# A change to a kernel

A Trainium2 kernel in raw Bass. Each change is traced through the code before it is run; then its result is given, and at the end why.

## The inputs

From the reference program:

~~~python
kernel_name = 'mk_flamingo_gated_d1_seqx_r4_f1c723'
~~~

The reference program's inputs, by name, type and shape:

~~~text
x: float32 [4, 512, 512]
ctx_1024: float32 [4, 512, 256]
g_xattn: float32 [1]
g_ffn: float32 [1]
L0_xattn_Wq: float32 [128, 256]
L0_xattn_bq: float32 [128]
L0_xattn_Wk: float32 [128, 256]
L0_xattn_bk: float32 [128]
L0_ffn_gate_w: float32 [64, 512]
L0_ffn_w_gate: float32 [64, 512, 352]
L0_ffn_w_up: float32 [64, 512, 352]
L0_ffn_w_down: float32 [64, 352, 512]
L0_ffn_sh_gate: float32 [704, 512]
L0_ffn_sh_up: float32 [704, 512]
L0_ffn_sh_down: float32 [512, 704]
~~~

## The kernel

This version passes the check below. Parts that the changes do not touch are left out, as marked.

~~~python
import concourse.bass as bass
from concourse import mybir
from contextlib import ExitStack
P = 128
B, L, H, C, D = 4, 512, 512, 256, 128
T = B * L
E, F, TOPK, CAP = 64, 352, 6, 128
NT = T // P
NTB = L // P
FSH = 2 * F
ROW = H + E
GU = 4 * F
WALL = 2 * GU + 3 * H
ROWS = T + P
EPS = 1e-5
FP = mybir.dt.float32
FR = mybir.dt.float32r
I32 = mybir.dt.int32
ALU = mybir.AluOpType
ACT = mybir.ActivationFunctionType
AX = mybir.AxisListType
BF = mybir.dt.bfloat16
HF = mybir.dt.float16
SLOTS = E * CAP
NOSLOT = 2 * SLOTS
RING = 6
FOUND = -2.0e38
ABSENT = 3.0e38
FKS = [128, 128, F - 256]
EARLY = [0, 4, 8, 12, 13, 14]
LOOPED = 6
LISTS = 2
NXG = 4
NOB = 4
UNITS = {"G": slice(0, GU), "U": slice(GU, 2 * GU), "D": slice(2 * GU, WALL)}
PIECES = {"G": [(P, 0, GU)], "U": [(P, GU, 2 * GU)],
          "D": [(P, 2 * GU, 2 * GU + 2 * H), (FKS[2], 2 * GU + 2 * H, WALL)]}
def plan_jobs():
    jobs = [("s", t, h) for t in EARLY for h in range(2)]
    lead = len(jobs)
    rest = [("s", t, h) for t in range(NT) if t not in EARLY for h in range(2)]
    n = len(rest)
    for e in range(E):
        jobs.append(("e", e, 0))
        if rest and (e + 1) * n // (E - 8) > n - len(rest):
            jobs.append(rest.pop(0))
    assert not rest
    return jobs, lead
class Plan:
    def __init__(self):
        self.jobs, self.lead = plan_jobs()
        jobs = self.jobs
        self.job_of = {j[1]: n for n, j in enumerate(jobs) if j[0] == "e"}
# ... lines 54 to 60 left out
        self.out_no, k = {}, 0
# ... lines 62 to 66 left out
        self._results()
        self.lists_at = self.lead - LISTS
        self._units()
        self._fetches()
    def _results(self):
        late = [n for n in self.out_no if n >= self.lead and self.jobs[n][0] == "s"]
        assert len(late) % 2 == 0
        self.kept = {a: b for a, b in zip(late[0::2], late[1::2])}
        self.pair = {b: a for a, b in self.kept.items()}
        ring = [n for n in self.out_no if n >= LOOPED and n not in self.kept]
        self.ring_no = {n: i for i, n in enumerate(ring)}
        self.before = {b: a for b, a in zip(ring[NOB:], ring)}
        self.before.update({b: a for b, a in zip(late[2::2], late[0::2])})
        self.started, self.added, k = {}, {}, 0
        for n in self.out_no:
            if n in self.kept:
                continue
            self.started[n] = k
            k += 2 if n in self.pair else 1
            self.added[n] = k
            if n in self.pair:
                self.added[self.pair[n]] = k
        assert k == self.outs
    def place(self, n):
        kind, k, _ = self.jobs[n]
        if n < self.lead:
            return (0, 1, 2)[k - (NT - NTB)] if k >= NT - NTB else None
        return k % 2 if kind == "e" else 2
    def x_no(self, n):
        return EARLY.index(self.jobs[n][1]) + 1 if n < self.lead else len(EARLY) + self.src_no[n] + 1
    def _units(self):
        up_, down_ = [(e, u) for e in range(E) for u in ("G", "U")], [(e, "D") for e in range(E)]
        def may(unit, n, behind):
            e, u = unit
            if e < 2:
                return n >= LOOPED if e == 0 else n > self.lists_at
            return self.job_of[e - 2] + (1 if u == "D" else -behind) <= n - 1
        def due(unit):
            return self.job_of[unit[0]] + (unit[1] == "D")
# ... lines 106 to 135 left out
    def turns(self, n):
        s = self.src_no[n + 1] if self.lead <= n + 1 < len(self.jobs) else None
        return s if s is not None and self.first_use[s] == n + 1 else None
    def wset(self, n):
        j = self.jobs[n]
        return j[2] if j[0] == "s" else 2 + j[1]
def build(nc, x, xtr, ctxt, gx, gf, wq, bq, wk, bk, gw, wg, wu, wd, sg, su, sd, cst, y, rows):
    ctx = ExitStack()
    plan = Plan()
    jobs, NJ = plan.jobs, len(plan.jobs)
    def sb(stack, name, shape, dt=FP):
        return stack.enter_context(nc.sbuf_tensor(name, shape, dt))
    def sem(name):
        return ctx.enter_context(nc.semaphore(name))
    ident = sb(ctx, "ident", [P, P])[:, :]
    SWH = [sb(ctx, f"SWH{s}", [P, WALL], FR) for s in range(2)]
    SWL = [sb(ctx, f"SWL{s}", [P, WALL], FR) for s in range(2)]
    with ExitStack() as split:
        RA = [sb(split, f"RA{s}", [P, WALL]) for s in range(2)]
    with ExitStack() as early:
        xrh = sb(early, "xrh", [P, 512], FR)
        xrl = sb(early, "xrl", [P, 512], FR)
        l2T = [sb(early, f"l2T{i}", [P, 512]) for i in range(2)]
        sge = sb(early, "sge", [P, F])
        hge = sb(early, "hge", [P, 384])
        hEh = sb(early, "hEh", [P, 384], FR)
        hEl = sb(early, "hEl", [P, 384], FR)
        obe = sb(early, "obe", [P, H])
    RW = [sb(ctx, f"RW{s}", [P, WALL]) for s in range(2)]
    idx = sb(ctx, "idx", [P, E], I32)
    wc = sb(ctx, "wc", [P, NXG])
    tg2 = sb(ctx, "tg2", [P, 4])
    tgx, tgf = tg2[:, 2:3], tg2[:, 3:4]
    PS = [ctx.enter_context(nc.psum_tensor(f"PS{i}", [P, 512], FP)) for i in range(8)]
    actx = ExitStack()
    xs0 = sb(actx, "xs0", [P, NTB, H])
    cx1 = sb(actx, "cx1", [P, 2, L])
    wqs = sb(actx, "wqs", [P, 2, D])
    wks = sb(actx, "wks", [P, 2, D])
    QT = sb(actx, "QT", [P, L])
    KT = sb(actx, "KT", [P, L])
# ... lines 177 to 184 left out
    r2 = sb(actx, "r2", [P, RING, ROW])
# ... lines 186 to 191 left out
    spare, tok1 = cs[:, 2 * P + E:2 * P + E + 1], cs[:, 2 * P + E + 1:]
# ... lines 193 to 207 left out
    key = sb(actx, "key", [P, 3, E])
    li = sb(actx, "li", [P, 2, E])
    acc_of = lambda tile: li[:, tile % 2, :]
    xt = sb(actx, "xt", [P, 4, L])
    actx.close()
    WH, WL = [None, None], [None, None]
    XG = [sb(ctx, f"XG{i}", [P, ROW]) for i in range(NXG)]
# ... lines 215 to 225 left out
    def mixed(b, i):
        return (i,) if b < B - 1 else ((0, 1), (2,), (3,), ())[i]
    def mix_bank(b, i):
        return 4 if i % 2 == 0 or 0 < b < B - 1 else 6 if b == 0 else 2
    def energy_bank(b, m):
        return 2 if b else (2, 4, 6, 7)[m]
    def turn_order(b):
        return (0, 1, 2, 3) if b < 2 else (2, 0, 1, 3)
    def turn_no(b, m):
        return 4 * b + turn_order(b).index(m) + 1
    def turn_bank(b, m):
        return (0, 1, 2, 4)[m]
    f32 = lambda ap: ap.bitcast(FP)
    def dest(w):
        return (SWH[w], SWL[w]) if w < 2 else (WH[w % 2], WL[w % 2])
    def raw_of(w):
        return RA[w] if w < 2 else RW[1 - w % 2]
    def x_of(n):
        if n < LOOPED:
            return xrh, xrl
        return xTh[plan.place(n)], xTl[plan.place(n)]
    def x_of_tile(tile):
        if tile >= NT - NTB:
            return XG[tile - (NT - NTB)][:, 0:512]
        return l2T[tile % 2][:, :]
    def split_of_tile(tile):
        if tile >= NT - NTB:
            return xTh[tile - (NT - NTB)], xTl[tile - (NT - NTB)]
        return xrh, xrl
    def h_of(n):
        return (sge, hge, hEh, hEl) if n < LOOPED else (sgl, hg, hTh, hTl)
    def out_of(n):
        if n < LOOPED:
            return obe
        return kept if n in plan.kept else ob[plan.ring_no[n] % NOB]
    def banks_of(n):
        return (5, 3) if n < LOOPED else (2 + 2 * (n % 2), 3 + 2 * (n % 2))
    in_x = [sem(f"in_x{i}") for i in range(2)]
    in_ctx = [sem(f"in_ctx{i}") for i in range(2)]
    in_xt = sem("in_xt")
    in_w, in_cst, in_g, in_gw = (sem(f"in_{n}") for n in ("w", "cst", "g", "gw"))
    raw = {(u, i): sem(f"raw{u}{i}") for u in "GUD" for i in range(2)}
    out_z = sem("out_z")
    out_x = [sem(f"out_x{i}") for i in range(2)]
    out_row = [sem(f"out_row{i}") for i in range(RING)]
    xg = [sem(f"xg{i}") for i in range(NXG)]
    xh = [sem(f"xh{i}") for i in range(NXG)]
    acc = sem("acc")
    pe_pj, pe_en, pe_ta, pe_xm, pe_t2, pe_lg, pe_ps, pe_li, pe_tg, pe_gu, pe_th, pe_dn = (
        sem(f"pe_{n}") for n in ("pj", "en", "ta", "xm", "t2", "lg", "ps", "li", "tg", "gu", "th", "dn"))
    (act_tg, act_lT, act_qk, act_ex, act_at, act_AT, act_xc, act_n2, act_l2, act_lg, act_oe, act_sc, act_wh, act_xT, act_si,
     act_hT, act_wc, act_ob) = (sem(f"act_{n}") for n in ("tg", "lT", "qk", "ex", "at", "AT", "xc", "n2", "l2", "lg", "oe", "sc",
                                                  "wh", "xT", "si", "hT", "wc", "ob"))
    (dve_z, dve_c, dve_st1, dve_st2, dve_mv1, dve_mv2, dve_rs, dve_mx, dve_rc, dve_AT, dve_x2, dve_v8, dve_nm,
     dve_mr, dve_mk, dve_pk, dve_key, dve_k8, dve_di, dve_ci, dve_ex, dve_oc, dve_list, dve_rr, dve_ix, dve_sw, dve_wl, dve_xT, dve_hg, dve_hT,
     dve_pad, dve_gt) = (sem(f"dve_{n}") for n in (
         "z", "c", "st1", "st2", "mv1", "mv2", "rs", "mx", "rc", "AT", "x2", "v8", "nm", "mr", "mk", "pk",
         "key", "k8", "di", "ci", "ex", "oc", "list", "rr", "ix", "sw", "wl", "xT", "hg", "hT", "pad", "gt"))
# ... lines 284 to 287 left out
    def raw_in(w, u):
        return (32 if u == "D" else 16) * (w // 2 + 1)
    def high_no(w, u):
        return 3 * w + "GUD".index(u) + 1 if w < 2 else 7 + plan.unit_no[w - 2, u]
    def low_dve(w, u):
        return plan.unit_no[w - 2, u] + 1
    low_dve_early = {(0, "U"): 1, (1, "G"): 2, (1, "U"): 3}
    low_pool_early = {(0, "G"): 1, (0, "D"): 2, (1, "D"): 3}
    def low_pool(w, u):
        return low_pool_early[w, u]
    def wait_low(g, w, u):
        if (w, u) in low_dve_early:
            g.wait_ge(dve_sw, low_dve_early[w, u])
        elif w >= 2:
            g.wait_ge(dve_wl, low_dve(w, u))
        if (w, u) in low_pool_early:
            g.wait_ge(pool_wl, low_pool(w, u))
    def wait_first(g, b):
        if b < 2:
            g.wait_ge(pool_rs1, 9 * (b + 1))
        else:
            g.wait_ge(pool_rsb, 9 * (b - 1))
    def wait_second(g, b):
        if b == 0:
            g.wait_ge(pool_rs2, 8)
        elif b < B - 1:
            g.wait_ge(pool_rsb, 9 * b)
        else:
            g.wait_ge(dve_rs, 13)
    def wait_row(g, tile):
        g.wait_ge(out_row[tile % RING], 16 * (tile // RING + 1))
    def wait_fetched(g, s):
        kind = plan.srcs[s][0]
        count = sum(plan.srcs[r][0] == kind for r in range(s % NXG, s + 1, NXG))
        g.wait_ge((xg if kind == "e" else xh)[s % NXG], 16 * count)
    def wait_x(g, tile):
        g.wait_ge(act_l2, tile + 1)
        if tile in EARLY:
            g.wait_ge(dve_xT, EARLY.index(tile) + 1)
    def wait_turned(g, s):
        g.wait_ge(pe_tg, s + 1)
        g.wait_ge(act_xT, len(EARLY) + s + 1)
    def over_raw(g, w):
        g.wait_ge(act_wh, 3 * w + 3)
        g.wait_ge(dve_sw, 2 * w + 1)
        g.wait_ge(pool_wl, w + 2)
    def over_early(g):
        g.wait_ge(pe_lg, NT - NTB)
        g.wait_ge(pe_dn, LOOPED)
        g.wait_ge(acc, 16 * (LOOPED // 2))
    def over_small(g):
        g.wait_ge(pe_ta, 4 * B)
        g.wait_ge(pe_en, 4 * B)
        g.wait_ge(pe_pj, 2 * B)
        g.wait_ge(out_z, 32)
    def over_x(g):
        g.wait_ge(act_n2, 4 * (B - 1))
        g.wait_ge(out_x[0], 32)
    def over_first(g):
        g.wait_ge(pe_xm, 4 * B)
        g.wait_ge(act_n2, 4 * B)
        g.wait_ge(out_x[1], 32)
    def over_second(g):
        g.wait_ge(pe_lg, NT)
        g.wait_ge(pe_ps, NT)
        g.wait_ge(pool_sc, NT)
        for i in range(RING):
            wait_row(g, NT - 1 - i)
        g.wait_ge(in_gw, 16)
        g.wait_ge(in_cst, 32)
        g.wait_ge(pe_li, NT)
        g.wait_ge(pool_lT, 4 * B)
        g.wait_ge(dve_ix, 2)
    def sync(sp):
        def load_x(b):
            if b >= 2:
                sp.wait_ge(act_n2, 4 * (b - 1))
                sp.wait_ge(out_x[b % 2], 16)
            sp.dma_start(xs[b % 2][:, :, :], x[b].rearrange("(i p) n -> p i n", p=P)).then_inc(in_x[b % 2], 16)
        def load_xt(b):
            if b:
                sp.wait_ge(pool_lT, 4 * b)
            sp.dma_start(xt[:, :, :], xtr[b].rearrange("(c p) l -> p c l", p=P)).then_inc(in_xt, 16)
        def load_ctx(b):
            if b >= 2:
                sp.wait_ge(pe_pj, 2 * (b - 1))
            sp.dma_start(cxs[b % 2][:, :, :], ctxt[b].rearrange("(k p) n -> p k n", p=P)).then_inc(in_ctx[b % 2], 16)
        def load_raw(w, u):
            t = raw_of(w)
            if w >= 4:
                wait_low(sp, w - 2, u)
            elif w >= 2 and u == "G":
                if w == 2:
                    over_raw(sp, 1)
                else:
                    over_early(sp)
            if w < 2:
                cols = slice(w * F, (w + 1) * F)
                g_, u_, d_ = sg[:, cols], su[:, cols], sd[w * F:(w + 1) * F, :]
            else:
                g_, u_, d_ = wg[w - 2], wu[w - 2], wd[w - 2]
            s = raw[u, w % 2]
            if u in "GU":
                src = (g_ if u == "G" else u_).rearrange("(p k) f -> p k f", k=4)
                sp.dma_start(t[:, UNITS[u]].rearrange("p (k f) -> p k f", k=4), src).then_inc(s, 16)
            else:
                o = 2 * GU
                sp.dma_start(t[:, o:o + 2 * H], d_[0:256, :].rearrange("(p k) n -> p (k n)", k=2)).then_inc(s, 16)
                sp.dma_start(t[0:FKS[2], o + 2 * H:o + 3 * H], d_[256:F, :]).then_inc(s, 16)
        def store_x(b):
            sp.wait_ge(dve_x2, 4 * b + 4)
            sp.dma_start(y[b * L:(b + 1) * L, :].rearrange("(i p) n -> p i n", p=P),
                         xs[b % 2][:, :, :]).then_inc(out_x[b % 2], 16)
        def store_row(tile):
            sp.wait_ge(pool_sc, tile + 1)
            sp.dma_start(rows[tile * P:(tile + 1) * P, :], r2[:, tile % RING, :]).then_inc(out_row[tile % RING], 16)
        load_ctx(0)
        sp.dma_start(wqs[:, :, :], wq.rearrange("(k p) d -> p k d", p=P)).then_inc(in_w, 16)
        sp.dma_start(wks[:, :, :], wk.rearrange("(k p) d -> p k d", p=P)).then_inc(in_w, 16)
        sp.dma_start(bqk[:, 0:1], bq).then_inc(in_w, 16)
        sp.dma_start(bqk[:, 1:2], bk).then_inc(in_w, 16)
        load_xt(0)
        load_ctx(1)
        load_x(0)
        load_raw(0, "G")
        load_x(1)
        sp.wait_ge(dve_z, 1)
        sp.dma_start(y[T:ROWS, :], r2[:, RING - 1, 0:H]).then_inc(out_z, 16)
        sp.dma_start(rows[T:ROWS, :], r2[:, RING - 1, :]).then_inc(out_z, 16)
        for w, u in ((0, "U"), (0, "D")):
            load_raw(w, u)
        load_xt(1)
        for w, u in ((1, "G"), (1, "U"), (1, "D")):
            load_raw(w, u)
        for b in range(B):
            if b + 2 < B:
                load_ctx(b + 2)
            if b >= 2:
# ... lines 426 to 448 left out
    def tensor(pe):
        def project(b, k):
            if k == 0:
                pe.wait_ge(in_ctx[b % 2], 16 * (b // 2 + 1))
                pe.wait_ge(in_w, 64)
            if b == 3:
                pe.wait_ge(dve_hg, 2)
            elif b:
                pe.wait_ge(act_qk, 2 * (b - 1) + k + 1)
            w = (wqs, wks)[k]
            for c in range(2):
                t = pe.matmul(PS[(5, 3)[k]][:, :], w[:, c, :], cxs[b % 2][:, c, :], start=(c == 0), stop=(c == 1))
            t.then_inc(pe_pj, 1)
        def energy(b, m):
            pe.wait_ge(act_qk, 2 * b + 2)
            if b:
                pe.wait_ge(act_ex, 4 * b + m)
            pe.matmul(PS[energy_bank(b, m)][:, :], QT[:, m * P:(m + 1) * P], KT[:, :], start=True, stop=True).then_inc(pe_en, 1)
        def transpose_at(b, m):
            pe.wait_ge(act_at, 4 * b + m + 1)
            if m == 0 and b >= 2:
                wait_x(pe, 4 * (b - 1) - 1)
            elif m == 2 and b:
                pe.wait_ge(act_ex, 4 * b + 4)
            elif m == 3 and b:
                pe.wait_ge(dve_x2, 4 * b)
            for c in range(4):
                t = pe.transpose(PS[turn_bank(b, m)][:, c * P:(c + 1) * P], At[:, m, c * P:(c + 1) * P], ident)
            t.then_inc(pe_ta, 1)
# ... lines 478 to 501 left out
        def route_transpose(b, i):
            tile = 4 * b + i
            pe.wait_ge(act_n2, tile + 1)
            if tile:
                wait_x(pe, tile - 1)
            for c in range(4):
                t = pe.transpose(PS[0][:, c * P:(c + 1) * P], r2[:, tile % RING, c * P:(c + 1) * P], ident)
            t.then_inc(pe_t2, 1)
        def route_logits(b, i):
            tile = 4 * b + i
            pe.wait_ge(act_l2, tile + 1)
            if tile:
                pe.wait_ge(dve_key, tile)
            else:
                pe.wait_ge(in_gw, 16)
            if tile >= 2:
                pe.wait_ge(dve_list, tile - 1)
            for c in range(4):
                t = pe.matmul(logits, x_of_tile(tile)[:, c * P:(c + 1) * P], gws[:, c, :], start=(c == 0), stop=(c == 3))
            t.then_inc(pe_lg, 1)
        def route_slots(b, i):
            tile = 4 * b + i
            j = tile % 2
            pe.wait_ge(dve_mk, tile + 1)
            if tile:
                pe.wait_ge(pool_run, tile)
            else:
                pe.wait_ge(dve_c, 3)
            pe.matmul(places, tri[:, :], mk[:, j, :], start=True, stop=False)
            pe.matmul(places, ones[:, :], run[:, tile % 4, :], start=False, stop=True).then_inc(pe_ps, 1)
        def enlist(b, i, read):
            tile = 4 * b + i
            pe.wait_ge(dve_oc, tile + 1)
            pe.wait_ge(act_oe, tile + 1)
            pe.wait_ge(act_lg, read)
            if tile:
                pe.wait_ge(dve_list, tile)
            for k in range(TOPK):
                t = pe.matmul(lists, oc[:, k, :], oe[:, k, :], start=(k == 0), stop=(k == TOPK - 1))
            t.then_inc(pe_li, 1)
        def x_transposes(s):
            wait_fetched(pe, s)
            pe.wait_ge(dve_xT, len(EARLY) + s)
            if s == 0:
                wait_x(pe, NT - 1)
            for c in range(4):
                t = pe.transpose(PS[0][:, c * P:(c + 1) * P], XG[s % NXG][:, c * P:(c + 1) * P], ident)
            t.then_inc(pe_tg, 1)
# ... lines 550 to 597 left out
        def h_transposes(n):
            hg_ = h_of(n)[1]
            pe.wait_ge(dve_hg, n + 1)
            if n == 0 or n == LOOPED:
                pe.wait_ge(dve_pad, 1 + n // LOOPED)
            pairs = hg_[:, 0:2 * P].rearrange("p (m k) -> p k m", k=2)
            for c in range(3):
                t = pe.transpose(PS[1][:, c * P:(c + 1) * P], pairs[:, c, :] if c < 2 else hg_[:, 2 * P:3 * P], ident)
            t.then_inc(pe_th, 1)
        def down(n):
            w = plan.wset(n)
            wh, wl = dest(w)
            _, _, hh, hl = h_of(n)
            bank = plan.dbank[n]
            pe.wait_ge(dve_hT, n + 1)
            if w >= 2 or n < 2:
                wait_low(pe, w, "D")
            if plan.first[n]:
                before = [m for m in range(n) if plan.final[m] and plan.dbank[m] == bank]
                if before:
                    pe.wait_ge(act_ob, plan.out_no[before[-1]] + 1)
                elif bank == 7:
                    pe.wait_ge(dve_ix, 2)
            k = 0
            for c in range(3):
                m = FKS[c]
                o = 2 * GU + c * H
                for a, w_ in ((hh, wh), (hh, wl), (hl, wh)):
                    k += 1
                    t = pe.matmul(PS[bank][:, :], a[0:m, c * P:(c + 1) * P], w_[0:m, o:o + H],
                                  start=(k == 1 and plan.first[n]), stop=(k == 9 and plan.final[n]))
            t.then_inc(pe_dn, 1)
        project(0, 0)
        project(0, 1)
        for m in range(NTB):
            energy(0, m)
        transpose_at(0, 0)
        project(1, 0)
        transpose_at(0, 1)
        project(1, 1)
        transpose_at(0, 2)
        transpose_at(0, 3)
# ... lines 640 to 684 left out
        for n in range(LOOPED, NJ + 1):
# ... lines 686 to 696 left out
                enlist(b, 0, 4 * b + 2)
                route_slots(b, 1)
            elif i <= 3:
                enlist(b, i - 1, 4 * b + i + 1)
                route_slots(b, i)
            elif i == 4:
                enlist(b, 3, NT)
            if n == plan.lead - 1:
                x_transposes(plan.turns(n))
            if i >= 2:
                down(n - 1)
            if n < NJ:
                h_transposes(n)
            if 0 < i < 3:
                route_logits(b, i + 1)
    def scalar(act):
        def lT_high(b, i):
            if i == 0:
                act.wait_ge(in_xt, 16 * (b + 1))
            if b:
                act.wait_ge(pe_xm, 4 * (b - 1) + i + 1)
            cols = slice(i * P, (i + 1) * P)
            act.activation(lTh[:, :, cols], xt[:, :, cols], ACT.Copy).then_inc(act_lT, 1)
        def project(b, k):
            act.wait_ge(pe_pj, 2 * b + k + 1)
            if b == 0:
                act.wait_ge(in_w, 64)
            else:
                act.wait_ge(pe_en, 4 * b)
            act.activation((QT, KT)[k][:, :], PS[(5, 3)[k]][:, :], ACT.Identity, bias=bqk[:, k:k + 1]).then_inc(act_qk, 1)
        def exponent(b, m):
            act.wait_ge(pe_en, 4 * b + m + 1)
            act.wait_ge(dve_mx, 4 * b + m + 1)
            if b:
                act.wait_ge(pe_ta, 4 * b)
            act.activation(At[:, m, :], PS[energy_bank(b, m)][:, :], ACT.Exp, bias=sm[:, 0, m:m + 1],
                           accum_out=sm[:, 1, m:m + 1]).then_inc(act_ex, 1)
        def normalise(b, m):
            act.wait_ge(dve_rc, 4 * b + m + 1)
            act.activation(At[:, m, :], At[:, m, :], ACT.Copy, scale=sm[:, 2, m:m + 1]).then_inc(act_at, 1)
        def at_high(b, m):
            act.wait_ge(pe_ta, turn_no(b, m))
            if b:
                act.wait_ge(pe_xm, 4 * b)
            src = PS[turn_bank(b, m)][:, :].rearrange("p (c m) -> p c m", c=4)
            act.activation(ATh[:, :, m * P:(m + 1) * P], src, ACT.Copy).then_inc(act_AT, 1)
        def less_mean(b, i):
            xb = xs[b % 2]
            wait_first(act, b)
            act.activation(xb[:, i, :], xb[:, i, :], ACT.Identity, bias=rs[:, b % 2, 4, i:i + 1]).then_inc(act_xc, 1)
        def layer2(b, tiles):
            wait_second(act, b)
            act.wait_ge(dve_st2, 4 * b + 4)
            for i in tiles:
                tile = 4 * b + i
                if tile == RING - 1:
                    act.wait_ge(out_z, 32)
                if tile >= RING:
                    wait_row(act, tile - RING)
                    act.wait_ge(pe_t2, tile - RING + 1)
                act.activation(r2[:, tile % RING, 0:H].rearrange("p (k m) -> p k m", k=4),
                               xs[b % 2][:, i, :].rearrange("p (m k) -> p k m", k=4), ACT.Identity,
                               bias=rs[:, 2, 4, i:i + 1], scale=rs[:, 2, 1, i:i + 1]).then_inc(act_n2, 1)
        def x_high(b, i):
            tile = 4 * b + i
            act.wait_ge(pe_t2, tile + 1)
# ... lines 763 to 767 left out
            elif 2 <= tile < NT - NTB:
                act.wait_ge(pe_lg, tile - 1)
            act.activation(x_of_tile(tile), PS[0][:, :], ACT.Copy).then_inc(act_l2, 1)
            if tile in EARLY:
                if 0 < tile < NT - NTB:
                    act.wait_ge(pe_gu, tile // 2)
                act.activation(split_of_tile(tile)[0][:, :], PS[0][:, :], ACT.Copy).then_inc(act_xT, 1)
        def route_copy(b, i):
            tile = 4 * b + i
            act.wait_ge(pe_lg, tile + 1)
            if tile >= RING:
                wait_row(act, tile - RING)
            act.activation(r2[:, tile % RING, H:ROW], logits, ACT.Copy).then_inc(act_lg, 1)
        def number(b, i):
            tile = 4 * b + i
            act.wait_ge(dve_ex, tile + 1)
            if tile:
                act.wait_ge(pe_li, tile)
            else:
                act.wait_ge(pe_pj, 6)
            act.activation(oe[:, :, :], ex[:, :, :], ACT.Copy, scale=tok1[:, tile:tile + 1]).then_inc(act_oe, 1)
        def score(b, i):
            tile = 4 * b + i
            sc = r2[:, tile % RING, H:ROW]
            act.wait_ge(dve_mr, tile + 1)
            act.wait_ge(dve_nm, 2 * tile + 2)
            act.activation(sc, sc, ACT.Exp, bias=rt[:, i, 0:1], accum_out=rt[:, i, 1:2]).then_inc(act_sc, 1)
        def split_high(w, u):
            h, _ = dest(w)
            act.wait_ge(raw[u, w % 2], raw_in(w, u))
            if w == 2:
                over_first(act)
            elif w == 3:
                over_second(act)
            for np_, a, b_ in PIECES[u]:
                t = act.activation(h[0:np_, a:b_], raw_of(w)[0:np_, a:b_], ACT.Copy)
            t.then_inc(act_wh, 1)
        def fetch(s):
            if plan.srcs[s][0] == "e":
                return
            k = plan.srcs[s][1]
            if s >= NXG:
                wait_turned(act, s - NXG)
            else:
                over_small(act)
                over_x(act)
            wait_row(act, k)
            act.dma_start(XG[s % NXG][:, :], rows[k * P:(k + 1) * P, :]).then_inc(xh[s % NXG], 16)
        def source_high(s):
            act.wait_ge(pe_tg, s + 1)
            kind, k, _ = plan.srcs[s]
            if kind == "e":
                act.activation(wc[:, s % NXG:s % NXG + 1], XG[s % NXG][:, H + k:H + k + 1], ACT.Copy).then_inc(act_wc, 1)
            act.activation(x_of(plan.first_use[s])[0][:, :], PS[0][:, :], ACT.Copy).then_inc(act_xT, 1)
        def silu(n):
            act.wait_ge(pe_gu, n + 1)
            if n:
                act.wait_ge(dve_hg, n)
            g = PS[banks_of(n)[0]][:, 0:F]
            if n < plan.lead:
                act.activation(h_of(n)[0][:, :], g, ACT.Tanh, scale=0.5).then_inc(act_si, 1)
            else:
                act.activation(h_of(n)[0][:, :], g, ACT.Silu).then_inc(act_si, 1)
        def h_high(n):
            act.wait_ge(pe_th, n + 1)
            act.activation(h_of(n)[2][:, :], PS[1][:, 0:384], ACT.Copy).then_inc(act_hT, 1)
# ... lines 834 to 1014 left out
    def vector(dve):
        def bn(w, b, i):
            t = dve.bn_stats(st[:, w, i, :], xs[b % 2][:, i, :])
            t.then_inc((dve_st1, dve_st2)[w], 1)
        def aggregate(w, b):
            dve.wait_ge((dve_st1, dve_st2)[w], 4 * b + 4)
            for i in range(NTB):
                t = dve.bn_aggr(mv[:, w, i, :], st[:, w, i, :])
            t.then_inc((dve_mv1, dve_mv2)[w], 1)
        def stats1(b, tiles):
            dve.wait_ge(in_x[b % 2], 16 * (b // 2 + 1))
            if b:
                dve.wait_ge(dve_mv1, b)
                wait_first(dve, b - 1)
            for i in tiles:
                bn(0, b, i)
# ... lines 1031 to 1054 left out
        def maximum(b, m):
            dve.wait_ge(pe_en, 4 * b + m + 1)
            dve.tensor_reduce(sm[:, 0, m:m + 1], PS[energy_bank(b, m)][:, :], AX.X, ALU.max, negate=True).then_inc(dve_mx, 1)
        def inverse(b, m):
            dve.wait_ge(act_ex, 4 * b + m + 1)
            dve.reciprocal(sm[:, 2, m:m + 1], sm[:, 1, m:m + 1]).then_inc(dve_rc, 1)
        def at_low(b, m):
            dve.wait_ge(act_AT, turn_no(b, m))
            src = PS[turn_bank(b, m)][:, :].rearrange("p (c m) -> p c m", c=4)
            dve.tensor_tensor(ATl[:, :, m * P:(m + 1) * P], src, f32(ATh[:, :, m * P:(m + 1) * P]),
                              ALU.subtract).then_inc(dve_AT, 1)
        def residual(b, i):
            xb = xs[b % 2]
            dve.wait_ge(pe_xm, 4 * b + i + 1)
            dve.wait_ge(act_xc, 4 * b + i + 1)
            dve.scalar_tensor_tensor(out=xb[:, i, :], in0=PS[mix_bank(b, i)][:, :], scalar=rs[:, b % 2, 1, i:i + 1], in1=xb[:, i, :],
                                     op0=ALU.mult, op1=ALU.add).then_inc(dve_x2, 1)
        def stats2(b, i):
            dve.wait_ge(dve_x2, 4 * b + i + 1)
            if b:
                dve.wait_ge(dve_mv2, b)
            bn(1, b, i)
# ... lines 1077 to 1089 left out
        def route_mark(b, i):
            tile = 4 * b + i
            j = tile % 2
            dve.wait_ge(dve_nm, 2 * tile + 2)
            if tile >= 2:
                dve.wait_ge(dve_mk, tile - 1)
            dve.match_replace(mr[:, j, :], v8[:, j, :], r2[:, tile % RING, H:ROW], FOUND).then_inc(dve_mr, 1)
            dve.wait_ge(dve_mr, tile + 1)
            if tile >= 2:
                dve.wait_ge(pool_run, tile - 1)
                dve.wait_ge(pe_ps, tile - 1)
            dve.tensor_scalar(mk[:, j, :], mr[:, j, :], FOUND, None, ALU.is_equal).then_inc(dve_mk, 1)
        def route_slots(b, i):
            tile = 4 * b + i
# ... lines 1104 to 1110 left out
            dve.scalar_tensor_tensor(out=key[:, 0, :], in0=ps, scalar=CAP - 0.5, in1=mk[:, j, :], op0=ALU.is_lt,
                                     op1=ALU.mult).then_inc(dve_pk, 1)
            dve.tensor_tensor(key[:, 1, :], base, ps, ALU.subtract).then_inc(dve_key, 1)
            dve.wait_ge(dve_pk, 2 * tile + 1)
            dve.wait_ge(dve_key, tile + 1)
            dve.tensor_tensor(key[:, 2, :], key[:, 0, :], key[:, 1, :], ALU.mult).then_inc(dve_pk, 1)
            dve.wait_ge(dve_pk, 2 * tile + 2)
            dve.max(k8[:, :], key[:, 2, :]).then_inc(dve_k8, 1)
        def route_hot(b, i):
            tile = 4 * b + i
            dve.wait_ge(dve_k8, tile + 1)
            dve.tensor_scalar(di[:, :], k8[:, 0:TOPK], -1.0, float(NOSLOT), ALU.mult, ALU.add).then_inc(dve_di, 1)
            if tile:
                dve.wait_ge(act_oe, tile)
            dve.tensor_tensor(ex[:, :, :], key[:, 2, :].unsqueeze(1).to_broadcast([P, TOPK, E]),
                              k8[:, 0:TOPK].unsqueeze(2).to_broadcast([P, TOPK, E]), ALU.is_equal).then_inc(dve_ex, 1)
            dve.wait_ge(dve_di, tile + 1)
            dve.tensor_scalar(ci[:, :], di[:, :], NOSLOT | (CAP - 1), None, ALU.bitwise_and).then_inc(dve_ci, 1)
            dve.wait_ge(dve_ci, tile + 1)
            if tile:
                dve.wait_ge(pe_li, tile)
            else:
                dve.wait_ge(pe_pj, 6)
            dve.tensor_tensor(oc[:, :, :], column.unsqueeze(1).to_broadcast([P, TOPK, P]),
                              ci[:, :].unsqueeze(2).to_broadcast([P, TOPK, P]), ALU.is_equal).then_inc(dve_oc, 1)
        def make_lists():
            dve.wait_ge(dve_list, NT)
            dve.tensor_scalar(key[:, 0, :], acc_of(NT - 1), 0.5, spare, ALU.is_lt, ALU.mult).then_inc(dve_ix, 1)
            dve.wait_ge(dve_ix, 1)
            dve.scalar_tensor_tensor(out=idx[:, :], in0=acc_of(NT - 1), scalar=-1.0, in1=key[:, 0, :], op0=ALU.add,
                                     op1=ALU.add).then_inc(dve_ix, 1)
        def add_list(b, i):
            tile = 4 * b + i
            if tile == NT - 1:
                dve.wait_ge(pe_li, tile + 1)
            else:
                dve.wait_ge(pe_ps, tile + 2)
            if tile:
                dve.wait_ge(dve_list, tile)
                dve.tensor_tensor(acc_of(tile), acc_of(tile - 1), lists, ALU.add).then_inc(dve_list, 1)
            else:
                dve.tensor_copy(acc_of(tile), lists).then_inc(dve_list, 1)
        def inverse_sum(b, i):
            tile = 4 * b + i
            dve.wait_ge(act_sc, tile + 1)
            if tile >= 4:
                dve.wait_ge(pool_sc, tile - 3)
            dve.reciprocal(rt[:, i, 2:3], rt[:, i, 1:2]).then_inc(dve_rr, 1)
        def split_low(w, u):
            h, l = dest(w)
            dve.wait_ge(act_wh, high_no(w, u))
            if w == 2:
                over_first(dve)
            elif w == 3:
                over_second(dve)
            for np_, a, b_ in PIECES[u]:
                t = dve.tensor_tensor(l[0:np_, a:b_], raw_of(w)[0:np_, a:b_], f32(h[0:np_, a:b_]), ALU.subtract)
            t.then_inc(dve_sw if w < 2 else dve_wl, 1)
        def x_low(b, i):
            tile = 4 * b + i
            if tile not in EARLY:
                return
            h, l = split_of_tile(tile)
            dve.wait_ge(act_xT, EARLY.index(tile) + 1)
            dve.tensor_tensor(l[:, :], PS[0][:, :], f32(h[:, :]), ALU.subtract).then_inc(dve_xT, 1)
        def source_low(s):
            h, l = x_of(plan.first_use[s])
            dve.wait_ge(act_xT, len(EARLY) + s + 1)
            dve.tensor_tensor(l[:, :], PS[0][:, :], f32(h[:, :]), ALU.subtract).then_inc(dve_xT, 1)
        def gate(n):
            s_, hg_, _, _ = h_of(n)
            bg, bu = banks_of(n)
            dve.wait_ge(act_si, n + 1)
            if n < plan.lead:
                dve.scalar_tensor_tensor(out=s_[:, :], in0=s_[:, :], scalar=1.0, in1=PS[bg][:, 0:F], op0=ALU.add,
                                         op1=ALU.mult).then_inc(dve_gt, 1)
                dve.wait_ge(dve_gt, n + 1)
                dve.scalar_tensor_tensor(out=hg_[:, 0:F], in0=s_[:, :], scalar=0.5, in1=PS[bu][:, 0:F], op0=ALU.mult,
                                         op1=ALU.mult).then_inc(dve_hg, 1)
            else:
                dve.tensor_tensor(hg_[:, 0:F], PS[bu][:, 0:F], s_[:, :], ALU.mult).then_inc(dve_hg, 1)
        def h_low(n):
            _, _, hh, hl = h_of(n)
            dve.wait_ge(act_hT, n + 1)
            dve.tensor_tensor(hl[:, :], PS[1][:, 0:384], f32(hh[:, :]), ALU.subtract).then_inc(dve_hT, 1)
# ... lines 1196 to 1292 left out
        over_small(dve)
        dve.memset(hg[:, F:384], 0.0).then_inc(dve_pad, 1)
        route_top(b - 1, 3)
        route_mark(b - 1, 3)
        for n in range(LOOPED, NJ + 1):
            todo = plan.todo[n]
            i = n - LOOPED
            if n >= plan.lead:
                h_low(n - 1)
            if n >= plan.lead - 1:
                for e, u in todo[0][:1]:
                    split_low(2 + e, u)
            if n >= plan.lead and plan.turns(n) is not None:
                source_low(plan.turns(n))
            if i == 0:
                add_list(b - 1, 2)
                route_slots(b - 1, 3)
            elif i == 1:
                add_list(b - 1, 3)
# ... lines 1312 to 1340 left out
                inverse_sum(b, i)
                if i < 3:
                    route_top(b, i + 1)
                    route_mark(b, i + 1)
            if 0 < i and n < plan.lead - 1:
                for e, u in todo[0][:1]:
                    split_low(2 + e, u)
            for e, u in todo[0][1:] + todo[1]:
                split_low(2 + e, u)
    def gpsimd(pool):
        def rstd1(b):
            ve, r, t = (rs[:, b % 2, k, :] for k in range(3))
            at = 9 * b
            pool.wait_ge(dve_mv1, b + 1)
            pool.wait_ge(pool_nh, 3)
            pool.tensor_scalar(ve, mv[:, 0, :, 1], EPS, None, ALU.add).then_inc(pool_rs1, 1)
            pool.wait_ge(pool_rs1, at + 1)
            pool.tensor_tensor(r, ve, rs[:, b % 2, 3, :], ALU.pow).then_inc(pool_rs1, 1)
            pool.wait_ge(pool_rs1, at + 2)
            pool.tensor_tensor(t, r, r, ALU.mult).then_inc(pool_rs1, 1)
            pool.wait_ge(pool_rs1, at + 3)
            pool.tensor_tensor(t, t, ve, ALU.mult).then_inc(pool_rs1, 1)
            pool.wait_ge(pool_rs1, at + 4)
            pool.tensor_scalar(t, t, -0.5, 1.5, ALU.mult, ALU.add).then_inc(pool_rs1, 1)
            pool.wait_ge(pool_rs1, at + 5)
            pool.tensor_tensor(r, r, t, ALU.mult).then_inc(pool_rs1, 1)
            pool.wait_ge(pool_rs1, at + 6)
            pool.wait_ge(act_tg, 1)
            pool.tensor_scalar(r, r, tgx, None, ALU.mult).then_inc(pool_rs1, 1)
            pool.wait_ge(pool_rs1, at + 7)
            pool.tensor_tensor(t, mv[:, 0, :, 0], r, ALU.mult).then_inc(pool_rs1, 1)
            pool.wait_ge(pool_rs1, at + 8)
            pool.tensor_scalar(rs[:, b % 2, 4, :], t, -1.0, None, ALU.mult).then_inc(pool_rs1, 1)
        def rstd_both(b):
            w = (b + 1) % 2
# ... lines 1376 to 1380 left out
            pool.wait_ge(act_n2, 4 * b)
            pool.tensor_scalar(ve, mv[:, :, :, 1], EPS, None, ALU.add).then_inc(pool_rsb, 1)
            pool.wait_ge(pool_rsb, at + 1)
            pool.tensor_tensor(r, ve, half, ALU.pow).then_inc(pool_rsb, 1)
            pool.wait_ge(pool_rsb, at + 2)
            pool.tensor_tensor(t, r, r, ALU.mult).then_inc(pool_rsb, 1)
            pool.wait_ge(pool_rsb, at + 3)
            pool.tensor_tensor(t, t, ve, ALU.mult).then_inc(pool_rsb, 1)
            pool.wait_ge(pool_rsb, at + 4)
# ... lines 1390 to 1418 left out
        def count(b, i):
            tile = 4 * b + i
            pool.wait_ge(dve_mk, tile + 1)
            if tile >= 3:
                pool.wait_ge(pe_ps, tile - 2)
            if tile:
                pool.wait_ge(pool_run, tile)
            else:
                pool.wait_ge(dve_c, 3)
            pool.tensor_tensor(run[:, (tile + 1) % 4, :], run[:, tile % 4, :], mk[:, tile % 2, :],
                               ALU.add).then_inc(pool_run, 1)
        def scale_score(b, i):
            tile = 4 * b + i
            sc = r2[:, tile % RING, H:ROW]
            pool.wait_ge(dve_rr, tile + 1)
            pool.tensor_scalar(sc, sc, rt[:, i, 2:3], tgf, ALU.mult, ALU.mult).then_inc(pool_sc, 1)
        def lT_low(b, i):
            pool.wait_ge(act_lT, 4 * b + i + 1)
            cols = slice(i * P, (i + 1) * P)
            pool.tensor_tensor(lTl[:, :, cols], xt[:, :, cols], f32(lTh[:, :, cols]), ALU.subtract).then_inc(pool_lT, 1)
        def split_low(w, u):
            h, l = dest(w)
            pool.wait_ge(act_wh, high_no(w, u))
            for np_, a, b_ in PIECES[u]:
                t = pool.tensor_tensor(l[0:np_, a:b_], raw_of(w)[0:np_, a:b_], f32(h[0:np_, a:b_]), ALU.subtract)
            t.then_inc(pool_wl, 1)
        def fetch(s):
# ... lines 1446 to 1450 left out
            if e == 0:
# ... lines 1452 to 1454 left out
                for i in range(RING):
                    wait_row(pool, NT - 1 - i)
            pool.indirect_dma_start(out=XG[s % NXG][:, :], out_offset=None, in_=rows[:, :],
                                    in_offset=bass.IndirectOffsetOnAxis(ap=idx[:, e:e + 1], axis=0)
                                    ).then_inc(xg[s % NXG], 16)
        def accumulate(n):
            if n not in plan.started:
                return
            k = jobs[n][1]
            pool.wait_ge(act_ob, plan.out_no[n] + 1)
            if plan.started[n]:
                pool.wait_ge(acc, 16 * plan.started[n])
            if jobs[n][0] == "s":
                for m in ([plan.pair[n]] if n in plan.pair else []) + [n]:
                    k = jobs[m][1]
                    bb = k // NTB
                    pool.wait_ge(out_x[bb % 2], 16 * (bb // 2 + 1))
                    pool.dma_start(y[k * P:(k + 1) * P, :], out_of(m)[:, :], accum_op=ALU.add).then_inc(acc, 16)
            else:
                if k == 0:
                    pool.wait_ge(out_x[0], 32)
                    pool.wait_ge(out_x[1], 32)
                    pool.wait_ge(out_z, 32)
                pool.indirect_dma_start(out=y[:, :], out_offset=bass.IndirectOffsetOnAxis(ap=idx[:, k:k + 1], axis=0),
                                        in_=out_of(n)[:, :], in_offset=None, compute_op=ALU.add).then_inc(acc, 16)
        for w in range(3):
            pool.memset(rs[:, w, 3, :], -0.5).then_inc(pool_nh, 1)
        lT_low(0, 0)
        lT_low(0, 1)
        rstd1(0)
        lT_low(0, 2)
        lT_low(0, 3)
        rstd1(1)
# ... lines 1488 to 1530 left out
        def _(g):
            sync(g)
        @block.scalar
        def _(g):
            scalar(g)
        @block.tensor
        def _(g):
            tensor(g)
        @block.vector
        def _(g):
            vector(g)
        @block.gpsimd
        def _(g):
            gpsimd(g)
    ctx.close()
def kernel(x, ctx_1024, g_xattn, g_ffn, L0_xattn_Wq, L0_xattn_bq, L0_xattn_Wk, L0_xattn_bk, L0_ffn_gate_w,
# ... lines 1547 to 1562 left out
        "gx": c(np.asarray(g_xattn).reshape(1, 1)), "gf": c(np.asarray(g_ffn).reshape(1, 1)),
        "wq": c(np.asarray(L0_xattn_Wq).T), "bq": c(np.asarray(L0_xattn_bq).reshape(D, 1)),
        "wk": c(np.asarray(L0_xattn_Wk).T), "bk": c(np.asarray(L0_xattn_bk).reshape(D, 1)),
        "gw": c(np.asarray(L0_ffn_gate_w).T), "wg": c(L0_ffn_w_gate), "wu": c(L0_ffn_w_up), "wd": c(L0_ffn_w_down),
        "sg": c(np.asarray(L0_ffn_sh_gate).T), "su": c(np.asarray(L0_ffn_sh_up).T),
        "sd": c(np.asarray(L0_ffn_sh_down).T), "cst": cst,
    }
    args = [nc.dram_tensor(f"i_{n}", a.shape, mb.dt.from_np(a.dtype), kind="ExternalInput").ap()
            for n, a in arrays.items()]
    y = nc.dram_tensor("o_y", (ROWS, H), FP, kind="ExternalOutput").ap()
    rows = nc.dram_tensor("rows", (ROWS, ROW), FP, kind="Internal").ap()
    build(nc, *args, y, rows)
    r = run_bass_kernel_spmd(nc, [{f"i_{n}": a for n, a in arrays.items()}], core_ids=[0])
    return r.results[0]["o_y"][0:T].reshape(B, L, H)
~~~

## The check

Each version is built for the chip and then run in the instruction-level simulator with its race detector on. The run must end, and the outputs must be finite and agree with the reference within bounds. A version can fail by a data race, a semaphore race, a deadlock, NaN or inf, wrong values, a read of memory that it has not written, or a refusal by the build. The simulator fills memory that was never written with NaN and refuses most reads of bytes that still belong to an earlier tile.

## Change 1, to the kernel above

~~~diff
--- before.py
+++ after.py
@@ -32,6 +32,7 @@
 LISTS = 2
 NXG = 4
 NOB = 4
+JOINED = [(57, 58), (59, 60), (61, 62)]
 UNITS = {"G": slice(0, GU), "U": slice(GU, 2 * GU), "D": slice(2 * GU, WALL)}
 PIECES = {"G": [(P, 0, GU)], "U": [(P, GU, 2 * GU)],
           "D": [(P, 2 * GU, 2 * GU + 2 * H), (FKS[2], 2 * GU + 2 * H, WALL)]}
@@ -73,6 +74,8 @@
         assert len(late) % 2 == 0
         self.kept = {a: b for a, b in zip(late[0::2], late[1::2])}
         self.pair = {b: a for a, b in self.kept.items()}
+        self.joined = {self.job_of[a]: self.job_of[b] for a, b in JOINED}
+        self.joins = {b: a for a, b in self.joined.items()}
         ring = [n for n in self.out_no if n >= LOOPED and n not in self.kept]
         self.ring_no = {n: i for i, n in enumerate(ring)}
         self.before = {b: a for b, a in zip(ring[NOB:], ring)}
@@ -81,9 +84,11 @@
         for n in self.out_no:
             if n in self.kept:
                 continue
-            self.started[n] = k
+            self.started[n] = self.started[self.joins[n]] if n in self.joins else k
             k += 2 if n in self.pair else 1
             self.added[n] = k
+            if n in self.joins:
+                self.added[self.joins[n]] = k
             if n in self.pair:
                 self.added[self.pair[n]] = k
         assert k == self.outs
@@ -148,6 +153,10 @@
     def sem(name):
         return ctx.enter_context(nc.semaphore(name))
     ident = sb(ctx, "ident", [P, P])[:, :]
+    with ExitStack() as late:
+        picked = [sb(late, f"picked{j}", [P, P])[:, :] for j in range(len(JOINED))]
+        common = [sb(late, f"common{j}", [P, P])[:, :] for j in range(len(JOINED))]
+        every = sb(late, "every", [P, P])[:, :]
     SWH = [sb(ctx, f"SWH{s}", [P, WALL], FR) for s in range(2)]
     SWL = [sb(ctx, f"SWL{s}", [P, WALL], FR) for s in range(2)]
     with ExitStack() as split:
@@ -164,6 +173,8 @@
     RW = [sb(ctx, f"RW{s}", [P, WALL]) for s in range(2)]
     idx = sb(ctx, "idx", [P, E], I32)
     wc = sb(ctx, "wc", [P, NXG])
+    joint = sb(ctx, "joint", [P, 8 + len(JOINED)])
+    idj = sb(ctx, "idj", [P, len(JOINED)], I32)
     tg2 = sb(ctx, "tg2", [P, 4])
     tgx, tgf = tg2[:, 2:3], tg2[:, 3:4]
     PS = [ctx.enter_context(nc.psum_tensor(f"PS{i}", [P, 512], FP)) for i in range(8)]
@@ -236,6 +247,13 @@
     def turn_bank(b, m):
         return (0, 1, 2, 4)[m]
     f32 = lambda ap: ap.bitcast(FP)
+    JOIN0 = JOINED[0][0]
+    fid_of = lambda e: joint[:, e - JOIN0:e - JOIN0 + 1]
+    spare2 = joint[:, 7:8]
+    twice = joint[:, 8:8 + len(JOINED)]
+    last_shared = max(n for n, j in enumerate(jobs) if j[0] == "s")
+    join_at = plan.job_of[JOIN0]
+    join_no = {b: j for j, b in enumerate(plan.joins)}
     def dest(w):
         return (SWH[w], SWL[w]) if w < 2 else (WH[w % 2], WL[w % 2])
     def raw_of(w):
@@ -271,6 +289,8 @@
     xg = [sem(f"xg{i}") for i in range(NXG)]
     xh = [sem(f"xh{i}") for i in range(NXG)]
     acc = sem("acc")
+    pe_pk, pe_mg, dve_sp, dve_dg, dve_cm, dve_tw, dve_ij, dve_mg = (
+        sem(n) for n in ("pe_pk", "pe_mg", "dve_sp", "dve_dg", "dve_cm", "dve_tw", "dve_ij", "dve_mg"))
     pe_pj, pe_en, pe_ta, pe_xm, pe_t2, pe_lg, pe_ps, pe_li, pe_tg, pe_gu, pe_th, pe_dn = (
         sem(f"pe_{n}") for n in ("pj", "en", "ta", "xm", "t2", "lg", "ps", "li", "tg", "gu", "th", "dn"))
     (act_tg, act_lT, act_qk, act_ex, act_at, act_AT, act_xc, act_n2, act_l2, act_lg, act_oe, act_sc, act_wh, act_xT, act_si,
@@ -339,7 +359,7 @@
         g.wait_ge(pe_ta, 4 * B)
         g.wait_ge(pe_en, 4 * B)
         g.wait_ge(pe_pj, 2 * B)
-        g.wait_ge(out_z, 32)
+        g.wait_ge(out_z, 48)
     def over_x(g):
         g.wait_ge(act_n2, 4 * (B - 1))
         g.wait_ge(out_x[0], 32)
@@ -413,6 +433,7 @@
         load_x(1)
         sp.wait_ge(dve_z, 1)
         sp.dma_start(y[T:ROWS, :], r2[:, RING - 1, 0:H]).then_inc(out_z, 16)
+        sp.dma_start(y[ROWS:ROWS + P, :], r2[:, RING - 1, 0:H]).then_inc(out_z, 16)
         sp.dma_start(rows[T:ROWS, :], r2[:, RING - 1, :]).then_inc(out_z, 16)
         for w, u in ((0, "U"), (0, "D")):
             load_raw(w, u)
@@ -627,6 +648,19 @@
                     t = pe.matmul(PS[bank][:, :], a[0:m, c * P:(c + 1) * P], w_[0:m, o:o + H],
                                   start=(k == 1 and plan.first[n]), stop=(k == 9 and plan.final[n]))
             t.then_inc(pe_dn, 1)
+        def pick():
+            pe.wait_ge(act_ob, plan.out_no[last_shared] + 1)
+            for j in range(len(JOINED)):
+                pe.wait_ge(dve_dg, j + 2)
+                pe.matmul(PS[7][:, j * P:(j + 1) * P], every, picked[j], start=True, stop=True).then_inc(pe_pk, 1)
+        def join(b):
+            j = join_no[b]
+            a = plan.joins[b]
+            pe.wait_ge(act_ob, plan.out_no[a] + 1)
+            pe.wait_ge(dve_cm, len(JOINED))
+            if j:
+                pe.wait_ge(dve_mg, j)
+            pe.matmul(PS[7][:, :], common[j], out_of(a)[:, :], start=True, stop=True).then_inc(pe_mg, 1)
         project(0, 0)
         project(0, 1)
         for m in range(NTB):
@@ -703,6 +737,10 @@
                 enlist(b, 3, NT)
             if n == plan.lead - 1:
                 x_transposes(plan.turns(n))
+            if n == join_at:
+                pick()
+            if n - 1 in plan.joins:
+                join(n - 1)
             if i >= 2:
                 down(n - 1)
             if n < NJ:
@@ -750,7 +788,7 @@
             for i in tiles:
                 tile = 4 * b + i
                 if tile == RING - 1:
-                    act.wait_ge(out_z, 32)
+                    act.wait_ge(out_z, 48)
                 if tile >= RING:
                     wait_row(act, tile - RING)
                     act.wait_ge(pe_t2, tile - RING + 1)
@@ -1134,11 +1172,37 @@
             dve.tensor_tensor(oc[:, :, :], column.unsqueeze(1).to_broadcast([P, TOPK, P]),
                               ci[:, :].unsqueeze(2).to_broadcast([P, TOPK, P]), ALU.is_equal).then_inc(dve_oc, 1)
         def make_lists():
+            some = slice(JOIN0, JOIN0 + 6)
+            dve.tensor_scalar(spare2, spare, float(P - 1), None, ALU.add).then_inc(dve_sp, 1)
+            dve.wait_ge(dve_sp, 1)
             dve.wait_ge(dve_list, NT)
             dve.tensor_scalar(key[:, 0, :], acc_of(NT - 1), 0.5, spare, ALU.is_lt, ALU.mult).then_inc(dve_ix, 1)
             dve.wait_ge(dve_ix, 1)
+            dve.scalar_tensor_tensor(out=joint[:, 0:6], in0=acc_of(NT - 1)[:, some], scalar=-1.0, in1=key[:, 0, some], op0=ALU.add,
+                                     op1=ALU.add).then_inc(dve_sp, 1)
             dve.scalar_tensor_tensor(out=idx[:, :], in0=acc_of(NT - 1), scalar=-1.0, in1=key[:, 0, :], op0=ALU.add,
                                      op1=ALU.add).then_inc(dve_ix, 1)
+        def spread():
+            dve.wait_ge(pe_dn, last_shared + 1)
+            dve.wait_ge(dve_sp, 2)
+            dve.memset(every, 1.0).then_inc(dve_dg, 1)
+            for j, (_, e) in enumerate(JOINED):
+                dve.tensor_scalar(picked[j], ident, fid_of(e), None, ALU.mult).then_inc(dve_dg, 1)
+        def find_common():
+            for j, (e, _) in enumerate(JOINED):
+                dve.wait_ge(pe_pk, len(JOINED))
+                dve.tensor_scalar(common[j], PS[7][:, j * P:(j + 1) * P], fid_of(e), None, ALU.is_equal).then_inc(dve_cm, 1)
+            for j in range(len(JOINED)):
+                dve.wait_ge(dve_cm, j + 1)
+                dve.tensor_reduce(twice[:, j:j + 1], common[j], AX.X, ALU.max).then_inc(dve_tw, 1)
+            for j, (e, _) in enumerate(JOINED):
+                dve.wait_ge(dve_tw, j + 1)
+                dve.scalar_tensor_tensor(out=idj[:, j:j + 1], in0=twice[:, j:j + 1], scalar=spare2, in1=fid_of(e),
+                                         op0=ALU.mult, op1=ALU.max).then_inc(dve_ij, 1)
+        def join(b):
+            dve.wait_ge(act_ob, plan.out_no[b] + 1)
+            dve.wait_ge(pe_mg, join_no[b] + 1)
+            dve.tensor_tensor(out_of(b)[:, :], PS[7][:, :], out_of(b)[:, :], ALU.add).then_inc(dve_mg, 1)
         def add_list(b, i):
             tile = 4 * b + i
             if tile == NT - 1:
@@ -1299,6 +1363,8 @@
             i = n - LOOPED
             if n >= plan.lead:
                 h_low(n - 1)
+            if n - 2 in plan.joins:
+                join(n - 2)
             if n >= plan.lead - 1:
                 for e, u in todo[0][:1]:
                     split_low(2 + e, u)
@@ -1347,6 +1413,10 @@
                     split_low(2 + e, u)
             for e, u in todo[0][1:] + todo[1]:
                 split_low(2 + e, u)
+            if n == join_at - 1:
+                spread()
+            if n == join_at:
+                find_common()
     def gpsimd(pool):
         def rstd1(b):
             ve, r, t = (rs[:, b % 2, k, :] for k in range(3))
@@ -1474,8 +1544,15 @@
                 if k == 0:
                     pool.wait_ge(out_x[0], 32)
                     pool.wait_ge(out_x[1], 32)
-                    pool.wait_ge(out_z, 32)
-                pool.indirect_dma_start(out=y[:, :], out_offset=bass.IndirectOffsetOnAxis(ap=idx[:, k:k + 1], axis=0),
+                    pool.wait_ge(out_z, 48)
+                at = idx[:, k:k + 1]
+                if n in plan.joined:
+                    j = join_no[plan.joined[n]]
+                    at = idj[:, j:j + 1]
+                    pool.wait_ge(dve_ij, j + 1)
+                elif n in plan.joins:
+                    pool.wait_ge(dve_mg, join_no[n] + 1)
+                pool.indirect_dma_start(out=y[:, :], out_offset=bass.IndirectOffsetOnAxis(ap=at, axis=0),
                                         in_=out_of(n)[:, :], in_offset=None, compute_op=ALU.add).then_inc(acc, 16)
         for w in range(3):
             pool.memset(rs[:, w, 3, :], -0.5).then_inc(pool_nh, 1)
@@ -1569,7 +1646,7 @@
     }
     args = [nc.dram_tensor(f"i_{n}", a.shape, mb.dt.from_np(a.dtype), kind="ExternalInput").ap()
             for n, a in arrays.items()]
-    y = nc.dram_tensor("o_y", (ROWS, H), FP, kind="ExternalOutput").ap()
+    y = nc.dram_tensor("o_y", (ROWS + P, H), FP, kind="ExternalOutput").ap()
     rows = nc.dram_tensor("rows", (ROWS, ROW), FP, kind="Internal").ap()
     build(nc, *args, y, rows)
     r = run_bass_kernel_spmd(nc, [{f"i_{n}": a for n, a in arrays.items()}], core_ids=[0])
~~~

### Trace

1. Hunks in order.
 - `JOINED` names expert pairs (57,58), (59,60), (61,62).
 - `_results` adds `joined`/`joins` and alters `started` and `added`.
 - `late` stack: seven [128,128] fp32 buffers (`picked`, `common`, `every`), closed before `SWH`.
 - `joint` [P,11] and `idj` [P,3] I32; views `fid_of`, `spare2`, `twice`; constants `last_shared`, `join_at`, `join_no`.
 - Eight semaphores.
 - `out_z` waits become 48 in `over_small`, `layer2` and `accumulate`; a third zero store goes to y[ROWS:ROWS+P].
 - PE: `pick` and `join`, both on PS[7].
 - DVE: `make_lists` fills `joint`; `spread`, `find_common`, `join`.
 - Pool: `accumulate` uses `idj` for the first of a pair and waits `dve_mg` for the second.
 - `o_y` grows by P rows.

2. Job numbers. EARLY gives lead = 12, and `rest` holds n = 20 jobs. One is popped when (e+1)*20//56 exceeds the number popped; at e = 55 the left side is 20 and the last one leaves. So e55 = job 86, the last shared job = 87, e56 = 88, e57 = 89, e58 = 90, up to e63 = 95, and NJ = 96. Hence `last_shared` = 87, `join_at` = 89, and `joins` has keys 90, 92, 94. Job 87 is the h=1 half of its tile; `plan.out_no[last_shared]` needs it to be final, which fits the pairing, although the lines that set `out_no` are left out.

3. Counts of `acc`. Let e57 start at k. Then added[89] = k+1, started[90] = k, added[90] = k+2, and added[89] is raised to k+2. e59 starts at k+2. No shared job lies between the pair, so no other accumulate comes between. A wait at 16(k+1) would be ambiguous with two DMAs in flight; does one remain? Waits take `started` (k, k+2, ...) or `added` (k+2), and none uses k+1. The total still satisfies `assert k == self.outs`.

4. Memory under `late`. The buffers take 7*512 = 3584 bytes after `ident`, inside SWH0, which spans 4352*4 = 17408 bytes. Who still uses SWH0? Its readers are `down` and gate/up of the h=0 shared jobs, plus the early low-part subtractions that `wait_low` orders before PE. `spread` waits `dve.wait_ge(pe_dn, last_shared + 1)`, i.e. 88, before the memset. The Trainium skill (TensorE page) says matmuls start and complete in program order, so count 88 covers all earlier reads. `common` is written later on the same DVE queue.

5. Indices. Empty slots have idx = -1 + `spare` in T..ROWS-1, so `spare` = T+1+p if the spare row is per partition. Then `spare2` = spare+127 = T+128+p = ROWS+p, inside the new rows. `fid_of(57..62)` gives columns 0..5, filled by `joint[:, 0:6]` from columns 57..62. Column 7 is `spare2` and 8..10 are `twice`, so nothing overlaps. `spread` waits `dve_sp` 2, which covers both writes. `over_second` waits only `dve_ix` 2; the added read of li and key sits before the idx instruction on DVE. The Trainium skill (PSUM page) gives VectorE a strict FIFO queue, so count 2 also covers that read.

6. Matmul algebra. `pick`: out[p,q] = sum over k of every[k,p]*picked[k,q] = fid_b[q], since `picked` is ident scaled by the pointer scalar `fid_of(e)`. `common[p,q]` = (fid_b[q] == fid_a[p]). `join`: out[q,c] = sum over p of common[p,q]*ob_a[p,c], the row of a for the same token. DVE adds it to ob_b[q]. `twice[p]` is a row maximum, and `idj` = max(twice*spare2, fid_a) sends the moved row to ROWS+p. An empty slot shared by both at p sends a to ROWS+p and b to T+p. All values are integers near 2300 or less, exact in fp32. Operand shapes are 128x128 by 128x128 and 128x512, all fp32.

7. PS[7]. `pick` writes three column blocks, each with start=True. Does the second clear the first? Only bits are cleared, data stays, and nothing accumulates later. DVE reads only after `pe_pk` reaches 3, so PE never writes while DVE reads. The first `join` waits `dve_cm` 3; later ones wait `dve_mg` j. Before `pick`, `act_ob` of job 87 covers the ScalarE read of the last shared result. Is bank 7 free of expert results afterwards? `dbank` is assigned in the left-out part of `__init__`. A shared sum spans interleaved experts, so experts cannot share its bank while shared jobs run; for jobs 88 to 95 the printed lines do not settle it.

8. Progress around the additions. DVE iteration 88 ends in `spread`, needing pe_dn 88; PE issues `down(87)` in iteration 88, fed by `h_low(87)` at the start of DVE 88. PE iteration 89: `pick` waits for `act_ob` of 87 and dve_dg up to 4 (memset 1, picked 2..4). Existing `down(89)` in iteration 90 needs the result of 88 if experts share a bank, the same lag of two. DVE 89 ends in `find_common`, after `gate(89)` as far as the printed order shows, so `h_transposes(89)` is not starved by it.

9. `join` trips. PE 91 runs join(90), needing `act_ob` of 89 from `down(89)` in PE 90. DVE 92 runs join(90) after `h_low(91)`, needing `act_ob` of 90 and pe_mg 1. Middle pair: PE 93, DVE 94. Last: PE 95, DVE 96; the loop reaches NJ = 96, so the third `dve_mg` arrives. The placement of `scale_out` on ScalarE is left out; the lag agrees with the PE wait already needed by the next `down`.

10. Result slots. `ob` has four entries. e61 reuses e57's slot: could it overwrite before PE reads ob_57? If its write waits `added` of `before`, now k+2, it waits for the accumulate of e58, which waits `dve_mg` 1, which follows `pe_mg` 1. The same chain covers e63 over e59. In-place ob_b is written after `act_ob` and read by Pool after `dve_mg`.

11. y writes. e57 and e58 now accumulate with no wait between them. The Trainium skill (DMA page) warns that an accumulate overlapping another write to the same bytes loses one. Do any rows coincide? Common tokens of a go to ROWS+p, and empty slots common to both do too; remaining rows differ, and tokens within one list are distinct. Pool waits `dve_ij` j+1 before using `idj`. The actual bytes are disjoint; a detector that took the whole `y[:, :]` for every indirect write would object, and the printed lines do not settle that.

12. `out_z`. Three stores of 16 give 48, and all three printed waits are 48. `layer2` for tile 5 still holds r2 slot 5 until the zero source is read. The 128 new rows are zeroed before any redirected accumulate, which follows e0's wait on 48.

13. Weighing. No certain fault was found. The riskiest new access is the unordered pair of indirect accumulates into y, closed by `op0=ALU.mult, op1=ALU.max` in `find_common`, which makes the rows disjoint. Next is PS[7], guarded by `act_ob` of job 87 but dependent on the unseen `dbank`. The expected outcome is a pass, with a data race as the likeliest alternative.

Verdict before the run: it passes the check (chance of passing: 70 in 100).

### Result

The version passed the check. It also gave the right result on a Trainium2 chip.

## Why change 1 passed

A near version failed with a data race:

~~~text
PsumBankConflict: PSUM bank conflict (core 0): DVE READ(PS7) and the earlier PE WRITE(PS7) both use PSUM bank 7, partitions 0-31, and nothing orders them: the earlier instruction is PE instruction #4042 and engine DVE is only synchronized with PE instructions through #4040.
Prior Instruction I-7629 :  PE Matmult wait:S[dve_dg]>=4 out=[dt.float32@PS7_set+256:[[512, 128], [1, 128]]] in=[dt.float32@picked2_set:[[128, 128], [1, 128]], dt.float32@every_set:[[128, 128], [1, 128]]] start_tensor_calc=True stop_tensor_calc=True tile_size=(128, 128) tile_position=(0, 0)  update:S[pe_pk]++1
[cut]
~~~

From that version to this one:

~~~diff
--- before.py
+++ after.py
@@ -1191,5 +1191,5 @@
         def find_common():
             for j, (e, _) in enumerate(JOINED):
-                dve.wait_ge(pe_pk, j + 1)
+                dve.wait_ge(pe_pk, len(JOINED))
                 dve.tensor_scalar(common[j], PS[7][:, j * P:(j + 1) * P], fid_of(e), None, ALU.is_equal).then_inc(dve_cm, 1)
             for j in range(len(JOINED)):
~~~

The easiest place to break is bank 7 between `pick` and `find_common`. `pick` issues three matmuls into column blocks of `PS[7]`, each raising `pe_pk` by 1, and DVE then reads those blocks. The blocks are disjoint, but they are one bank. `dve.wait_ge(pe_pk, len(JOINED))` makes even the first DVE read wait for 3, so all three PE writes have completed.

With `j + 1`, the first read waited for 1 only. The message names the pair: a DVE read of PS7 against PE #4042, whose wait `dve_dg`>=4 and output offset 256 mark it as the third block (j=2). DVE was synchronised through #4040 only, which fits the first matmul, two instructions earlier. Columns did not matter.

The rule comes from the message and agrees with the Trainium skill (PSUM page): two engines may not use one bank and 32-partition quadrant at once, whatever the columns. That page reports wrong data and error 1004 on silicon; no chip run of the near version is shown.

On the way back, `pe.wait_ge(dve_cm, len(JOINED))` holds `join`'s writes until the three compares are done, and `dve_mg` orders each later one. In `y`, the `idj` redirection keeps a pair's rows apart.

The trace in hindsight. The forecast was right. Step 7 decided it: DVE reads "only after `pe_pk` reaches 3", the line the near version lacked, although step 13 ranked the `y` pair as riskier.

Step 11 is too broad in "with no wait between them": e58 still waits for its own `act_ob` count, for the `acc` count that e57 already met, and for `dve_mg`; what is missing is a wait for e57's accumulate.

The pass settles, for the simulator, the doubts over `dbank`, the ScalarE placement and whether the detector objects to two indirect writes over `y[:, :]`. The separate chip run gave the right result.

Steps 7, 8, 9 and 10 rested partly on left-out lines (`dbank`, `scale_out`), and step 5 on the assumed contents of `spare`.

To carry over. When one engine fills several column blocks of a PSUM bank and another reads them, check that the first read waits for the last write into that bank, not just for its own block, or that each later write into the bank waits for the reads before it.
